# A change to a kernel

A Trainium2 kernel in raw Bass. Each change is traced through the code before it is run; then its result is given, and at the end why.

## The inputs

From the reference program:

~~~python
kernel_name = 'mk_flamingo_gated_d4_seqx_r8_6d53f1'
~~~

The reference program's inputs, by name, type and shape:

~~~text
x: float32 [16, 256, 128]
ctx_1024: float32 [16, 64, 128]
mask_Bx1xSxS2_ik1: int32 [16, 1, 256, 64]
g_xattn: float32 [4]
g_ffn: float32 [4]
L0_xattn_WQ: float32 [16, 128, 64]
L0_xattn_WK: float32 [16, 128, 64]
L0_xattn_WV: float32 [16, 128, 64]
L0_xattn_WO: float32 [1024, 128]
L0_ffn_weight: float32 [128, 128]
L0_ffn_bias: float32 [128]
L0_ffn_delta_w: float32 [128, 4]
L0_ffn_delta_act: float32 [1]
L1_xattn_Wv: float32 [8, 8]
L1_xattn_Wk: float32 [8, 8]
L1_xattn_Wq: float32 [8, 8]
L1_ffn_proj: float32 [128, 16]
L1_ffn_C1: float32 [16, 64]
L1_ffn_Win1: float32 [129, 64]
L1_ffn_Wout1: float32 [512, 64]
L1_ffn_C2: float32 [16, 64]
L1_ffn_Win2: float32 [513, 64]
L1_ffn_Wout2: float32 [128, 64]
L2_xattn_w_sim: float32 [384]
L2_xattn_b_sim: float32 [1]
L2_xattn_W_qv: float32 [512, 128]
L2_xattn_b_qv: float32 [128]
L2_ffn_input_ids: int32 [2, 64]
L2_ffn_gate_w: float32 [16, 128]
L2_ffn_gate_b: float32 [16]
L2_ffn_w13: float32 [16, 128, 128]
L2_ffn_w2: float32 [16, 128, 64]
L2_ffn_w13_s: float32 [128, 128]
L2_ffn_w2_s: float32 [128, 64]
L3_xattn_Wq: float32 [128, 128]
L3_xattn_bq: float32 [128]
L3_xattn_Wk: float32 [128, 128]
L3_xattn_bk: float32 [128]
L3_xattn_Wv: float32 [128, 128]
L3_xattn_bv: float32 [128]
L3_xattn_Wp: float32 [128, 128]
L3_xattn_bp: float32 [128]
L3_ffn_Wg: float32 [128, 8]
L3_ffn_W_in: float32 [8, 128, 512]
L3_ffn_W_out: float32 [8, 256, 128]
~~~

## The kernel

This version passes the check below. Parts that the changes do not touch are left out, as marked.

~~~python
import concourse.bass as bass
from concourse import mybir
from contextlib import ExitStack
class Steps:
    def __init__(self, eng, sem):
        self.eng, self.sem, self.n, self.base = eng, sem, 0, 0
    def __call__(self, ins):
        ins.then_inc(self.sem, 1)
        self.n += 1
        self.eng.wait_ge(self.sem, self.base + self.n)
    def loop(self, start, end, per, body):
        before = self.n
# ... lines 13 to 17 left out
def flamingo_stack(nc, A, out):
    f32, bf16, i32, u32 = mybir.dt.float32, mybir.dt.bfloat16, mybir.dt.int32, mybir.dt.uint32
    ALU, ACT, AX = mybir.AluOpType, mybir.ActivationFunctionType, mybir.AxisListType
    MUL, ADD, SUB, MAX, MIN = ALU.mult, ALU.add, ALU.subtract, ALU.max, ALU.min
    ds = bass.ds
    B, S, D, T = 16, 256, 128, 64
    NT = B * S // 128
    H, HD = 16, D // 16
    TPG = 4
    NG = NT // TPG
# ... lines 28 to 31 left out
    E1 = 16
# ... lines 33 to 38 left out
    with ctx:
# ... lines 40 to 48 left out
        mean, rstd = sb("mean", [128, NT]), sb("rstd", [128, NT])
        lnt = sb("lnt", [128, 4, NT])
# ... lines 51 to 54 left out
        probsT = att[:, 2 * HT:4 * HT].rearrange("p (j n) -> p j n", j=2)
        vals = sb("vals", [128, 8, 128])
# ... lines 57 to 62 stand in the diff
        y = sb("y", [128, 2, D])
        tg = sb("tg", [128, 8])
        ident = sb("ident", [128, 128])
# ... lines 66 to 71 left out
        msplit, msplitT = sb("msplit", [128, 2, 128], bf16), sb("msplitT", [128, S], bf16)
        head8 = sb("head8", [128, H // 2])
        causal = sb("causal", [2 * T, 128], bf16)
        ones = sb("ones", [1, 128])
        warm = sb("warm", [1, 8])
# ... lines 77 to 86 left out
        lg = sb("lg", [128, NT, E1])
        kconst = sb("kconst", [128, 3, E1])
        gateb = sb("gateb", [128, NE2])
        psum = ctx.enter_context(nc.psum_tensor("bank", [128, 8 * 512], f32))
        bank = [psum[:, 512 * i:512 * (i + 1)] for i in range(8)]
# ... lines 92 to 96 left out
        ln_var, ln_root = sem("ln_var"), sem("ln_root")
        tables_done, pool_set = sem("tables_done"), sem("pool_set")
        kernel0_mm, kernel0_evac = sem("kernel0_mm"), sem("kernel0_evac")
        g_built, stats_ready = sem("g_built"), sem("stats_ready")
# ... lines 101 to 110 left out
        class Narrow:
            def __init__(self):
                self.xn, self.xT, self.xT_evac = sem("n_xn"), sem("n_xT"), sem("n_xT_evac")
                self.nat, self.free, self.split = sem("n_nat"), sem("n_free"), sem("n_split")
                self.nmT, self.nmT_evac = sem("n_nmT"), sem("n_nmT_evac")
# ... lines 116 to 121 left out
        class Front:
            def __init__(self):
                self.xn, self.xT, self.xT_evac = sem("front_xn"), sem("front_xT"), sem("front_xT_evac")
                self.lg, self.lg_evac = sem("front_lg"), sem("front_lg_evac")
        att_sems, narrow = Att(), Narrow()
        front_sems = Front()
# ... lines 128 to 136 left out
        ent_delta, ent_sqrt, routed, r_xn = sem("ent_delta"), sem("ent_sqrt"), sem("routed"), sem("r_xn")
# ... lines 138 to 141 left out
        m = type("L2Attention", (), {name: sem(f"m_{name}") for name in (
            "g2", "rb", "rb_evac", "u", "u_evac", "xn", "xT", "xT_evac", "s", "max", "sub", "exp", "normed", "pT", "pT_evac",
            "hq", "prod", "mT", "peak", "ew", "scaled", "eT", "wt", "hc", "hc_read", "w", "o", "o_read")})
        e = type("Experts", (), {name: sem(f"e_{name}") for name in (
# ... lines 146 to 157 stand in the diff
        LOADS = ((0, 1, 0, 4), (0, 1, 4, 10), (1, 2, 0, 10), (2, 4, 0, 10), (4, 8, 0, 10))
        LOAD_OF = (0, 1, 1, 2, 2, 2) + (3,) * 6 + (4,) * 12
# ... lines 160 to 181 left out
        xnT_all = big_b[:, 0:NT * 128]
        proj1, win1, wout1T = late(128, E1), late(128, 2, R1), late(128, 2, 128)
# ... lines 184 to 202 left out
        u2, g2, rb = scratch(big_a, 12288, 128, NG, D), scratch(big_a, 14336, 128, B * T), scratch(big_a, 6144, 96, B * T)
        rb3, w2x = big_a[0:96, 15360:15360 + B * T // 2].bitcast(bf16), scratch(big_a, 15872, 128, 3, 32)
# ... lines 205 to 221 left out
        outs3 = nc.dram_tensor("expert_outs", (TOP3 * B * S, D), f32).ap()
# ... lines 223 to 248 left out
        SETTLED, FIRST_NORMED, FIRST_SIMILAR = NT - TPG, 3 * TPG, 5 * TPG
# ... lines 250 to 345 left out
        def _(pe):
# ... lines 347 to 394 left out
            def attention0(s, G):
# ... lines 396 to 475 left out
                for b in range(B):
# ... lines 477 to 496 left out
                    pe.wait_ge(s.normed, 2 * b + 2)
# ... lines 498 to 509 left out
            def narrow_attention(L, s, G, down2=None):
# ... lines 511 to 513 left out
                def to_features(b):
                    pe.wait_ge(s.xn, t0 + b + 1)
                    if b and not wide:
                        pe.wait_ge(s.xT_evac, t0 + b)
# ... lines 518 to 521 left out
                    if b == 2 and wide:
                        pe.wait_ge(e.o_read, NG)
# ... lines 524 to 529 stand in the diff
                    dst = bank[7][:, S:2 * S] if b < 2 else bank[6][:, 0:S]
                    nc.tensor.matmul(dst, wblk[:, 1], xnT[:, b % 2, 0:S], start=True, stop=True).then_inc(s.q, 1)
                def natural(b, j):
                    pe.wait_ge(s.q_evac if wide else s.xT_evac, b + 1)
                    if b or j:
                        pe.wait_ge(s.free, 2 * t0 + 2 * b + j)
                    if b and j == 0 and wide:
                        pe.wait_ge(s.nmT_evac, t0 + b)
# ... lines 538 to 549 left out
                def turned(b):
# ... lines 551 to 555 left out
                    for c in range(2):
                        for i in range(4):
                            rows_i, at = slice(32 * i, 32 * i + 32), 256 * (i % 2) + 128 * c
# ... lines 559 to 566 left out
                def maxima_transposes(b):
                    pe.wait_ge(s.split, t0 + b + 1)
                    if not wide:
                        pe.wait_ge(s.xT_evac, min(b + 2, B))
# ... lines 571 to 576 stand in the diff
                    for c in range(2):
                        for i in range(4):
                            rows_i = slice(32 * i, 32 * i + 8)
                            mm = nc.tensor.matmul(bank[i][:, c * S:(c + 1) * S], sel[rows_i, c * 128:(c + 1) * 128],
                                                  msplitT[rows_i, :], start=False, stop=True, skip_group_check=True)
# ... lines 582 to 734 left out
            def quantised_ffn():
# ... lines 736 to 745 left out
                def attention_scores():
# ... lines 747 to 755 left out
                    mm.then_inc(narrow.nat, 1)
# ... lines 757 to 778 left out
            def mumoe(features_s, similarities):
                def gate_transposes(g):
                    pe.wait_ge(r_a4, g + 1)
                    for j in range(TPG):
# ... lines 783 to 805 stand in the diff
                                              start=True, stop=True)
                    mm.then_inc(front_sems.lg, 1)
                def rank1(g):
                    nc.tensor.matmul(bank[3][:, :], win1.rearrange("p k r -> p (k r)"), xnT_all[:, ds(g * GW, GW)],
                                     start=True, stop=True).then_inc(r_z1, 1)
                def gates(g, first=False):
# ... lines 812 to 814 left out
                    for k in range(2):
                        rows_k = slice(32 * k, 32 * k + E1)
# ... lines 817 to 840 left out
                def turn(g, first=False, second=False, last=False):
# ... lines 842 to 852 left out
                    if first:
                        logits(NG - 1)
                    if not last:
# ... lines 856 to 873 stand in the diff
                        warm_array(5, 0)
                rank1(0)
                gate_transposes(0)
                gates(0, first=True)
                warm_array(9, 0)
# ... lines 879 to 884 left out
            def similarity_steps():
                def features(g):
                    pe.wait_ge(m.xn, g + 1)
                    for j in range(TPG):
                        mm = nc.tensor.transpose(bank[0][:, j * 128:(j + 1) * 128], xn[:, g % 2, j], ident[:, :])
                    mm.then_inc(m.xT, 1)
                def similarities(g):
                    pe.wait_ge(m.xT_evac, g + 1)
                    if g:
                        pe.wait_ge(m.sub, g)
                    for j in range(TPG):
                        place, at = 2 * (j % 2) + j // 2, (2 * g + j // 2) * T
# ... lines 897 to 986 left out
            def warm_array(n, at):
                for _ in range(n):
                    nc.tensor.matmul(bank[at][:, :], identb[:, :], negI[:, :], start=True, stop=True)
# ... lines 990 to 1005 left out
                def features(g):
                    pe.wait_ge(front_sems.xn, F2S["xn"] + g + 1)
                    if g:
                        pe.wait_ge(e.cT_evac, g)
                    else:
                        pe.wait_ge(keys_evac, 2 * H + 8)
                    for j in range(TPG):
                        mm = nc.tensor.transpose(bank[7][:, j * 128:(j + 1) * 128], xn[:, g % 2, j], ident[:, :])
                    mm.then_inc(front_sems.xT, 1)
                def logits(g):
                    pe.wait_ge(front_sems.xT_evac, F2S["xT_evac"] + g + 1)
                    for j in range(TPG):
                        t = TPG * g + j
                        mm = nc.tensor.matmul(bank[7][:, j * NE2:(j + 1) * NE2], xnT_all[:, t * 128:(t + 1) * 128], gatewT,
                                              start=True, stop=True)
                    mm.then_inc(front_sems.lg, 1)
# ... lines 1022 to 1067 left out
            def experts3():
                chunks = CHUNKS3
                def features(q):
                    ex, i, n = chunks[q]
                    pe.wait_ge(k3.normed, q + 1)
                    if q:
                        pe.wait_ge(m.xT_evac, T3 + q)
                    for j in range(n):
                        mm = nc.tensor.transpose(bank[0][:, j * 128:(j + 1) * 128], xs[:, ex, i + j, 0:D], ident[:, :])
                    mm.then_inc(m.xT, 1)
# ... lines 1078 to 1110 left out
            attention0(att_sems, g0)
            pe.wait_ge(layer_done, 1)
# ... lines 1113 to 1119 stand in the diff
            pe.wait_ge(dma_w[1], 4 * 16)
            pe.wait_ge(dma_blk, 32)
            down2 = experts2(similarity_turns)
            pe.wait_ge(g_built, 2 * B)
            narrow_attention(3, narrow, g3, down2)
# ... lines 1125 to 1129 left out
        def _(act):
            def fold_weights():
                for n in range(0, 8, 2):
                    act.wait_ge(kernel0_mm, n + 1)
                    act.wait_ge(kernel0_evac, n)
                    src = bank[n][:, :]
                    if n < 4:
                        nc.scalar.copy(wqkT[:, 4 * n:4 * n + 4], src.rearrange("p (h d) -> p h d", h=4)).then_inc(kernel0_evac, 1)
                    else:
                        m = 2 * (n - 4)
                        for par in range(2):
                            cp = nc.scalar.copy(wvo[:, par, m:m + 2],
                                                src.rearrange("p (c q d) -> p c q d", c=2, q=2)[:, :, par])
                        cp.then_inc(kernel0_evac, 1)
# ... lines 1144 to 1156 left out
            def ffn_norms(g):
# ... lines 1158 to 1160 left out
                for j in range(TPG):
                    t = TPG * g + j
                    ins = nc.scalar.activation(unrounded[:, g % 2, j], x[:, t], ACT.Identity, bias=lnt[:, 2, t:t + 1],
                                               scale=rstd[:, t:t + 1])
# ... lines 1165 to 1177 left out
                def norms(b):
                    act.wait_ge(s.ready, 1 if 2 * b < TPG else 2)
                    if b:
                        act.wait_ge(s.xT, b)
                    for j in range(2):
                        t = 2 * b + j
                        ins = nc.scalar.activation(xn[:, 0, j], x[:, t], ACT.Identity, bias=lnt[:, 2, t:t + 1],
                                                   scale=rstd[:, t:t + 1])
                    ins.then_inc(s.xn, 1)
                def feature_evac(b):
                    act.wait_ge(s.xT, b + 1)
                    nc.scalar.copy(xnT[:, 0, 0:S], bank[6][:, 0:S]).then_inc(s.xT_evac, 1)
# ... lines 1190 to 1254 left out
            def narrow_attention(L, s, scale):
# ... lines 1256 to 1263 stand in the diff
                                         bias=colb[:, COL_BQ:COL_BQ + 1]).then_inc(s.q_evac, 1)
# ... lines 1265 to 1271 stand in the diff
                        nc.scalar.activation(pT[:, 2 * half:2 * half + 2].rearrange("p i c s -> p (i c s)"),
                                             psum[:, 1024 * half:1024 * (half + 1)], ACT.Exp, scale=scale).then_inc(s.exp, 1)
                def output_evac(b):
                    act.wait_ge(s.o, t0 + b + 1)
                    nc.scalar.copy(oF.rearrange("p c s -> p (c s)"), bank[7]).then_inc(s.o_evac, 1)
                def turned_evac(b):
                    act.wait_ge(s.yT, b + 1)
                    nc.scalar.copy(xnT[:, 1, S:2 * S], bank[6][:, S:2 * S]).then_inc(s.yT_evac, 1)
# ... lines 1280 to 1304 left out
            def similarity_row():
                for n in range(2):
                    act.wait_ge(m.rb, n + 1)
                    nc.scalar.activation(rb[:, n * 512:(n + 1) * 512], bank[3 + n][0:96, :], ACT.Identity,
                                         bias=colb[0:96, COL_BSIM:COL_BSIM + 1]).then_inc(m.rb_evac, 1)
# ... lines 1310 to 1313 left out
            def quantised_ffn():
# ... lines 1315 to 1320 left out
                nc.scalar.copy(xnT[:, 0], bank[0][:, :]).then_inc(q_xT_evac, 1)
                act.wait_ge(narrow.xT, 1)
                nc.scalar.copy(xnT[:, 1, 0:S], bank[6][:, 0:S]).then_inc(narrow.xT_evac, 1)
# ... lines 1324 to 1329 stand in the diff
                def rank_gates(g, k):
# ... lines 1331 to 1341 stand in the diff
                    tiles = slice(q * NT // 4, (q + 1) * NT // 4)
                    act.wait_ge(ent_delta, q + 1)
                    nc.scalar.activation(et2[:, tiles], et1[:, tiles], ACT.Sqrt).then_inc(ent_sqrt, 1)
                def turn(g, first=False, last=False):
# ... lines 1346 to 1358 left out
                    if first:
# ... lines 1360 to 1373 stand in the diff
                delta_roots(1)
                turn(0, first=True)
# ... lines 1376 to 1382 left out
            def layer3_keys(n):
                act.wait_ge(keys_mm, (5, 7)[n])
                nc.scalar.activation(khat[:, n * 512:(n + 1) * 512], bank[(5, 7)[n]][:, :], ACT.Identity,
                                     bias=colb[:, COL_BK:COL_BK + 1]).then_inc(keys_evac, 1)
            def layer3_gates():
                act.wait_ge(keys_mm, 6)
                nc.scalar.copy(wg3, bank[4][:, 0:NE3])
                nc.scalar.copy(wp3T.rearrange("p k d -> p (k d)"), bank[4][:, 128:384]).then_inc(keys_evac, 1)
            def layer3_products():
                act.wait_ge(keys_mm, 8)
                act.wait_ge(tables_done, 1)
                nc.scalar.activation(wp3x[:, D:PX + NE3], bank[7][:, 0:2 * NE3], ACT.Copy, scale=tg[:, 3:4]).then_inc(keys_evac, 1)
            def similar_features(g):
                act.wait_ge(m.xT, g + 1)
                nc.scalar.copy(xnT[:, g % 2], bank[0][:, :]).then_inc(m.xT_evac, 1)
# ... lines 1398 to 1416 left out
            def experts2():
                def features(g):
                    act.wait_ge(front_sems.xT, F2S["xT"] + g + 1)
                    nc.scalar.copy(xnT_all[:, g * GW:(g + 1) * GW], bank[7][:, :]).then_inc(front_sems.xT_evac, 1)
                def scores(g):
                    act.wait_ge(front_sems.lg, F2S["lg"] + g + 1)
# ... lines 1423 to 1447 left out
            def experts3():
                chunks = CHUNKS3
                def norms(q):
                    ex, i, n = chunks[q]
                    act.wait_ge(k3.root, LOAD_OF[q])
                    for j in range(i, i + n):
                        ins = nc.scalar.activation(xs[:, ex, j, 0:D], xs[:, ex, j, 0:D], ACT.Identity,
                                                   bias=slot_shift[:, ex, j:j + 1], scale=slot_root[:, ex, j:j + 1])
                    ins.then_inc(k3.normed, 1)
                def features(q):
                    w = chunks[q][2] * 128
                    act.wait_ge(m.xT, T3 + q + 1)
                    if q > 1:
                        act.wait_ge(e.h, e3["h"] + 2 * q - 2)
                    nc.scalar.copy(xsT[:, q % 2, 0:w], bank[0][:, 0:w]).then_inc(m.xT_evac, 1)
# ... lines 1463 to 1481 left out
                for g in range(NG):
                    act.wait_ge(dma_span[RETURN_OF[g]], 16 + 16 * TOP3)
                    for k in (0, 1) if g in SCALED_GROUPS else (1,):
                        for t in range(TPG * g, TPG * g + TPG):
# ... lines 1486 to 1495 stand in the diff
            attention0(att_sems)
# ... lines 1497 to 1503 stand in the diff
            narrow_attention(3, narrow, HD ** -0.5)
            experts3()
        @block.gpsimd
        def _(pool):
            step = Steps(pool, pool_step)
            def spread_keys(G):
                with pool.Fori(0, B) as b:
# ... lines 1511 to 1516 stand in the diff
                    pool.wait_ge(stats_ready, 8)
                for b in range(1 if n == 1 else 0, B):
                    if b > 1:
                        pool.wait_ge(s.xT, t0 + b - 1)
                    elif n == 1:
# ... lines 1522 to 1527 stand in the diff
                        t = 2 * b + j
                        ins = nc.gpsimd.tensor_scalar(xn[:, b % 2, j], x[:, t], mean[:, t:t + 1], rstd[:, t:t + 1], SUB, MUL)
                    ins.then_inc(s.xn, 1)
                    if n == 2:
                        pool.wait_ge(s.xn, t0 + b + 1)
# ... lines 1533 to 1539 left out
            def similarity_keys():
                step(nc.gpsimd.memset(w2x, 0.0))
                nc.gpsimd.tensor_copy(w2x[:, :, 0:1], colb[:, COL_W2:COL_W2 + 1].unsqueeze(1).broadcast_to([128, 3, 1])) \
# ... lines 1543 to 1554 stand in the diff
                step(tt(spread, ve, vo, ADD))
                step(ts(spread, spread, 1.0 / D, LN_EPS, MUL, ADD))
                step(tt(square, apart, apart, MUL))
                step(ts(square, square, 0.25, None, MUL))
                step(tt(v, spread, square, ADD))
                step(ts(r.bitcast(i32), v.bitcast(i32), -0.5, float(0x5f3759df), MUL, ADD))
                for _ in range(3):
                    step(tt(apart, r, r, MUL))
# ... lines 1563 to 1570 stand in the diff
                nc.gpsimd.tensor_tensor(blocks, blocks, qsc[:, g % 2, 2, :].unsqueeze(2).broadcast_to([128, 16, 32]),
                                        MUL).then_inc(q_done, 1)
            def rescaled(g):
                pool.wait_ge(q_rounded, 2 * g + 2)
                blocks = [v.rearrange("p j (n k) -> p (j n) k", k=32) for v in (unrounded[:, g % 2], xn[:, 1])]
# ... lines 1576 to 1595 left out
            def quantised_ffn():
                rescaled(NG - 2)
                pool.wait_ge(att_sems.ready, readied(NG - 1))
                for j in range(2):
                    ins = nc.gpsimd.tensor_scalar(xn[:, 0, j], x[:, j], mean[:, j:j + 1], rstd[:, j:j + 1], SUB, MUL)
                ins.then_inc(narrow.xn, 1)
                unscaled(NG - 1)
                rescaled(NG - 1)
            def mumoe():
# ... lines 1605 to 1613 stand in the diff
                    ins.then_inc(r_xn, 1)
                def squares(q):
# ... lines 1616 to 1622 left out
                def gates(g):
                    tiles = slice(TPG * g, TPG * g + TPG)
                    if g:
                        pool.wait_ge(r_aT, g)
                    nc.gpsimd.tensor_tensor(a4.rearrange("p j (k e) -> p j k e", k=4)[:, :, 0:2, 0:E1],
# ... lines 1628 to 1635 stand in the diff
                gates(1)
                for q in range(1, 4):
# ... lines 1638 to 1657 stand in the diff
                    if TPG * g == FIRST_SIMILAR:
                        pool.wait_ge(stats_ready, 5)
                    for j in range(TPG):
                        t = TPG * g + j
                        ins = nc.gpsimd.tensor_scalar(xn[:, g % 2, j], x[:, t], mean[:, t:t + 1], rstd[:, t:t + 1], SUB, MUL)
                    ins.then_inc(m.xn, 1)
            def norms_and_keys():
                def norms(g):
                    if g > 1:
                        pool.wait_ge(front_sems.xT, F2S["xT"] + g - 1)
                    for j in range(TPG):
                        t = TPG * g + j
                        ins = nc.gpsimd.tensor_scalar(xn[:, g % 2, j], x[:, t], mean[:, t:t + 1], rstd[:, t:t + 1], SUB, MUL)
                    ins.then_inc(front_sems.xn, 1)
# ... lines 1672 to 1675 left out
                pool.wait_ge(stats_ready, 6)
# ... lines 1677 to 1682 left out
                for g in range(2, NG):
                    keys(2 * g - 4)
                    keys(2 * g - 3)
                    if TPG * g == FIRST_NORMED:
                        pool.wait_ge(stats_ready, 7)
# ... lines 1688 to 1711 left out
            def from_slots():
                for q, (ex, start, n) in enumerate(CHUNKS3):
                    pool.wait_ge(e.o_read, e3["o_read"] + q + 1)
                    pool.wait_ge(k3.numbered, LOAD_OF[q] + 1)
                    for i in range(start, start + n):
                        nc.gpsimd.indirect_dma_start(
                            outs3, bass.IndirectOffsetOnAxis(numbers3[:, ex, i:i + 1].bitcast(u32), 0), xs[:, ex, i, 0:D], None,
                            bounds_check=TOP3 * B * S - 1, oob_is_err=False).then_inc(dma_slots, 16)
            pool.wait_ge(dma_const, 26 * 16)
            pool.wait_ge(keys_evac, 2 * H + 4)
            blank_rows()
            spread_keys(g1)
# ... lines 1724 to 1730 stand in the diff
            norms_and_keys()
            pool.wait_ge(dma_w[0], len(early) * 16)
            step(nc.gpsimd.tensor_scalar(pbias3[:, :], pbias3[:, :], tg[:, 3:4], None, MUL))
            attention_norms(2, narrow)
# ... lines 1735 to 1738 left out
        def _(dve):
# ... lines 1740 to 1744 left out
            def fold_weights():
                for n in range(1, 8, 2):
                    dve.wait_ge(kernel0_mm, n + 1)
                    dve.wait_ge(kernel0_evac, n)
                    src = bank[n][:, :]
                    if n < 4:
                        nc.vector.tensor_copy(wqkT[:, 4 * n:4 * n + 4], src.rearrange("p (h d) -> p h d", h=4)).then_inc(kernel0_evac, 1)
                    else:
                        m = 2 * (n - 4)
                        for par in range(2):
                            cp = nc.vector.tensor_copy(wvo[:, par, m:m + 2],
                                                       src.rearrange("p (c q d) -> p c q d", c=2, q=2)[:, :, par])
                        cp.then_inc(kernel0_evac, 1)
# ... lines 1758 to 1762 left out
            def ln_statistics(n):
                me, ve, mo, vo = (stats[:, :, k] for k in (1, 2, 4, 5))
                step(tensor_tensor(lnt[:, 0], me, mo, SUB))
                step(tensor_tensor(mean[:, :], me, mo, ADD))
                step(tensor_scalar(mean[:, :], mean[:, :], 0.5, None, MUL))
                step(tensor_tensor(lnt[:, 1], ve, vo, ADD))
                step(stt(lnt[:, 2], lnt[:, 0], 0.25, lnt[:, 0], MUL, MUL))
                step(stt(lnt[:, 3], lnt[:, 1], 1.0 / D, lnt[:, 2], MUL, ADD))
                tensor_scalar(lnt[:, 3], lnt[:, 3], LN_EPS, None, ADD).then_inc(ln_var, 1)
                dve.wait_ge(ln_root, n - 1)
                inverse_root(rstd[:, :], lnt[:, 3], rstd[:, :], lnt[:, 0], lnt[:, 1])
# ... lines 1774 to 1792 left out
            def norm(dst, t):
                return tensor_scalar(dst, x[:, t], mean[:, ds(t, 1)], rstd[:, ds(t, 1)], SUB, MUL)
# ... lines 1795 to 2109 left out
            def quantised_ffn():
# ... lines 2111 to 2115 left out
                step(nc.vector.drain())
# ... lines 2117 to 2120 left out
                stt(lnt[:, 2, last], mean[:, last], -1.0, rstd[:, last], MUL, MUL).then_inc(att_sems.ready, 1)
# ... lines 2122 to 2131 left out
            class Entmax:
                def __init__(self, q):
# ... lines 2134 to 2136 left out
                    self.lg, self.zs, self.d, self.s1, self.s2, self.et1, self.et2, self.scan0, self.stats = (
                        v[:, tiles] for v in (lg, zs, dz, s1, s2, et1, et2, scan0, estats))
                    self.small = [small[:, n, tiles] for n in range(8)]
                    self.k, self.ik = (kconst[:, r].unsqueeze(1).broadcast_to([128, NT // 4, E1]) for r in range(2))
# ... lines 2141 to 2147 stand in the diff
                    (g, rg, _, _, _, dm, vs, _), (me, ve, mo, vo) = self.small, (self.stats[:, :, k] for k in (1, 2, 4, 5))
                    step(tensor_tensor(dm, me, mo, SUB))
                    step(tensor_tensor(vs, ve, vo, ADD))
                    step(tensor_tensor(dm, dm, dm, MUL))
                    step(stt(g, vs, 4.0 / E1, dm, MUL, ADD))
# ... lines 2153 to 2164 left out
                def deltas(self):
                    o, tt, flat = self, tensor_tensor, lambda v: v.rearrange("p t e -> p (t e)")
# ... lines 2167 to 2177 left out
                def thresholds(self):
                    o, sm, reduce, tt = self, self.small, nc.vector.tensor_reduce, tensor_tensor
                    dve.wait_ge(ent_sqrt, o.count)
                    step(tt(o.et1, o.s1, o.et2, SUB))
                    step(tt(o.et2, o.et1, o.d, ALU.is_le))
                    step(reduce(sm[2], o.et2, AX.X, ADD))
                    step(tt(o.et2, o.k, o.wide(sm[2]), ALU.is_equal))
                    step(tt(o.et2, o.et2, o.et1, MUL))
# ... lines 2186 to 2197 stand in the diff
                    stt(z1s, bank[3][:, :], colb[:, COL_IN1:COL_IN1 + 1], g1s, ADD, MUL).then_inc(r_z1s, 1)
                def rank2(g):
                    dve.wait_ge(r_z2, g + 1)
                    dve.wait_ge(r_g_evac, 2 * g + 2)
                    stt(z2s, bank[6][:, :], colb[:, COL_IN2:COL_IN2 + 1], g2s, ADD, MUL).then_inc(r_z2s, 1)
                def output(g):
# ... lines 2204 to 2211 stand in the diff
                quarter[0].sorted()
                quarter[0].deltas()
# ... lines 2214 to 2238 left out
                for g in range(4, NG):
                    output(g - 1)
                    if g == 5:
                        step(nc.vector.drain())
# ... lines 2243 to 2255 left out
            def similarity_attention(last_output):
                first, rest = slice(0, FIRST_NORMED), slice(FIRST_SIMILAR, NT)
# ... lines 2258 to 2353 left out
                    dve.wait_ge(front_sems.lg_evac, F2S["lg_evac"] + g + 1)
# ... lines 2355 to 2526 left out
            attention0(att_sems)
            nc.vector.drain().then_inc(layer_done, 1)
            dve.wait_ge(layer_done, 1)
            output0 = quantised_ffn()
# ... lines 2531 to 2537 stand in the diff
            narrow_attention(3, narrow, output2)
# ... lines 2539 to 2598 left out
~~~

## The check

Each version is built for the chip and then run in the instruction-level simulator with its race detector on. The run must end, and the outputs must be finite and agree with the reference within bounds. A version can fail by a data race, a semaphore race, a deadlock, NaN or inf, wrong values, a read of memory that it has not written, or a refusal by the build. The simulator fills memory that was never written with NaN and refuses most reads of bytes that still belong to an earlier tile.

## Change 1, to the kernel above

~~~diff
--- before.py
+++ after.py
@@ -57,6 +57,7 @@
         xn = sb("xn", [128, 2, TPG, D])
         xnT = sb("xnT", [128, 2, GW])
         lgT = xnT
+        ahead = [xn[:, k // 2, 2 + k % 2] for k in range(4)]
         wvo = sb("wvo", [128, 2, 8, D])
         nmax = sb("nmax", [128, 2, H])
         rsum = sb("rsum", [128, 2, 2 * H])
@@ -146,12 +147,13 @@
             "cT", "cT_evac", "h", "nonlinear", "used", "act", "down", "o", "o_read", "routed")})
         dma_gates, dma_gb = sem("dma_gates"), [sem(f"dma_gb{n}") for n in range(2)]
         dma_gb_first, FIRST2, SECOND2 = sem("dma_gb_first"), 2, 4
-        F2S = {"xn": 3, "xT": NG, "xT_evac": NG, "lg": NG, "lg_evac": NG}
+        AHEAD, FA = 2 * TPG, 2
+        F2S = {"xn": 3, "xT": NG - FA, "xT_evac": NG - FA, "lg": NG - FA, "lg_evac": NG - FA}
         k3 = type("L3Routing", (), {name: sem(f"k_{name}") for name in (
             "root", "marked", "ranks", "slots", "softmax", "scaled", "numbered", "normed", "added")})
         dma_fill, dma_slots, dma_span = sem("dma_fill"), sem("dma_slots"), [sem(f"dma_span{n}") for n in range(5)]
         e3 = {"h": 9 * NG, "nonlinear": 9 * NG, "act": 8 * NG, "o": 0, "o_read": NG}
-        T3, F3S = NG, {"xn": NG + 3, "xT": 2 * NG, "xT_evac": 2 * NG, "lg": 2 * NG}
+        T3, F3S = NG, {"xn": NG + 3, "xT": 2 * NG - FA, "xT_evac": 2 * NG - FA, "lg": 2 * NG - FA}
         dma_second = [sem(f"dma_second{n}") for n in range(2)]
         SLOTTED, RETURNED = 16 * NT, 16 * NT + 16 * NE3 * CAP3 // 128
         SPANS = ((0, 1), (1, 2), (2, 4), (4, 8))
@@ -524,6 +526,8 @@
                     dst = bank[7 if wide and b < 2 else 6]
                     for j in range(2):
                         mm = nc.tensor.transpose(dst[:, j * 128:(j + 1) * 128], xn[:, b % 2, j], ident[:, :])
+                    if b >= B - AHEAD and not wide:
+                        mm = nc.tensor.transpose(dst[:, 3 * 128:4 * 128], ahead[b % 4], ident[:, :])
                     mm.then_inc(s.xT, 1)
                 def queries(b):
                     pe.wait_ge(s.xT_evac, t0 + b + 1)
@@ -571,6 +575,10 @@
                     nmT = (bank[4][:, 0:128] if wide else bank[6][:, S:S + 128]).bitcast(bf16)
                     for j in range(2):
                         mm = nc.tensor.transpose(nmT[:, j * 128:(j + 1) * 128], msplit[:, j], identb[:, :])
+                    if not wide and b + 1 >= B - AHEAD and b + 1 < B:
+                        t = b + 1 - (B - AHEAD)
+                        mm = nc.tensor.matmul(bank[6][:, 3 * 128:3 * 128 + E1], xnT_all[:, t * 128:(t + 1) * 128], proj1,
+                                              start=True, stop=True)
                     mm.then_inc(s.nmT, 1)
                 def shift(b):
                     pe.wait_ge(s.nmT_evac, t0 + b + 1)
@@ -783,23 +791,26 @@
                         mm = nc.tensor.transpose(bank[0][:, j * 128:(j + 1) * 128], a4[:, j], ident[:, :])
                     mm.then_inc(r_aT, 1)
                 def features(g):
-                    if g in (0, 1, 2):
-                        pe.wait_ge(front_sems.xn, g + 1)
+                    if g == FA:
+                        pe.wait_ge(r_xn, 1)
+                    elif g < FA + 4:
+                        pe.wait_ge(front_sems.xn, g - FA)
                     else:
-                        pe.wait_ge(r_xn, g - 2)
-                    if g > 1:
-                        pe.wait_ge(front_sems.xT_evac, g - 1)
+                        pe.wait_ge(r_xn, g - FA - 2)
+                    if g > FA + 1:
+                        pe.wait_ge(front_sems.xT_evac, g - FA - 1)
                     at = 4 + g % 2 if g < NG - 1 else 7
                     for j in range(TPG):
-                        mm = nc.tensor.transpose(bank[at][:, j * 128:(j + 1) * 128], xn[:, g % 2, j], ident[:, :])
+                        src = ahead[j] if g == FA else xn[:, g % 2, j]
+                        mm = nc.tensor.transpose(bank[at][:, j * 128:(j + 1) * 128], src, ident[:, :])
                     mm.then_inc(front_sems.xT, 1)
                 def logits(g):
-                    pe.wait_ge(front_sems.xT_evac, g + 1)
-                    if g > 1:
-                        pe.wait_ge(front_sems.lg_evac, g - 1)
+                    pe.wait_ge(front_sems.xT_evac, g - FA + 1)
+                    if g > FA + 1:
+                        pe.wait_ge(front_sems.lg_evac, g - FA - 1)
                     at = 6 + g % 2 if g < NG - 1 else 6
                     if g == NG - 1:
-                        pe.wait_ge(front_sems.lg_evac, g)
+                        pe.wait_ge(front_sems.lg_evac, g - FA)
                     for j in range(TPG):
                         t = TPG * g + j
                         mm = nc.tensor.matmul(bank[at][:, j * E1:(j + 1) * E1], xnT_all[:, t * 128:(t + 1) * 128], proj1,
@@ -856,18 +867,14 @@
                         rank1(g + 1)
                         gates(g + 1)
                     if first:
-                        pe.wait_ge(front_sems.lg_evac, NG)
+                        pe.wait_ge(front_sems.lg_evac, NG - FA)
                     rank2(g, 0)
                     if last:
                         pe.wait_ge(r_g_evac, 2 * NG - 1)
                         pe.wait_ge(m.g2, 3)
                         similarities(0)
                     rank2(g, 1).then_inc(r_z2, 1)
-                features(0)
-                features(1)
-                logits(0)
-                logits(1)
-                for g in range(2, NG - 1):
+                for g in range(FA, NG - 1):
                     features(g)
                     logits(g)
                     if g < NG - 2:
@@ -1113,7 +1120,7 @@
             quantised_ffn()
             pe.wait_ge(g_built, B)
             narrow_attention(1, narrow, g1)
-            warm_array(24, 0)
+            warm_array(4, 0)
             pe.wait_ge(layer_done, 3)
             features_s, similarities, similarity_turns = similarity_steps()
             mumoe(features_s, similarities)
@@ -1256,8 +1263,11 @@
                 wide, t0 = L == 3, 0 if L == 1 else B
                 def feature_evac(b):
                     act.wait_ge(s.xT, t0 + b + 1)
-                    nc.scalar.copy(xnT[:, (b if wide else b + 1) % 2, 0:S],
-                                   bank[7 if wide and b < 2 else 6][:, 0:S]).then_inc(s.xT_evac, 1)
+                    cp = nc.scalar.copy(xnT[:, (b if wide else b + 1) % 2, 0:S], bank[7 if wide and b < 2 else 6][:, 0:S])
+                    if b >= B - AHEAD and not wide:
+                        t = b - (B - AHEAD)
+                        cp = nc.scalar.copy(xnT_all[:, t * 128:(t + 1) * 128], bank[6][:, 3 * 128:4 * 128])
+                    cp.then_inc(s.xT_evac, 1)
                 def query_evac(b):
                     act.wait_ge(s.q, b + 1)
                     nc.scalar.activation(qT[:, b % 2], bank[7][:, S:2 * S] if b < 2 else bank[6][:, 0:S], ACT.Identity,
@@ -1265,7 +1275,10 @@
                 def maxima_evac(b):
                     act.wait_ge(s.nmT, t0 + b + 1)
                     nmT = bank[4][:, 0:128] if wide else bank[6][:, S:S + 128]
-                    nc.scalar.copy(msplitT[:, :], nmT.bitcast(bf16)).then_inc(s.nmT_evac, 1)
+                    cp = nc.scalar.copy(msplitT[:, :], nmT.bitcast(bf16))
+                    if not wide and b + 1 >= B - AHEAD and b + 1 < B:
+                        cp = nc.scalar.copy(lg[:, b + 1 - (B - AHEAD), 0:E1], bank[6][:, 3 * 128:3 * 128 + E1])
+                    cp.then_inc(s.nmT_evac, 1)
                 def exponentials(b):
                     act.wait_ge(s.shifted, t0 + b + 1)
                     for half in range(2):
@@ -1324,6 +1337,13 @@
                 act.wait_ge(q_xT, turned_to(NG - 1))
                 nc.scalar.copy(xnT[:, 0], bank[0][:, :]).then_inc(q_xT_evac, 1)
             def mumoe(first_similar):
+                def norms(g):
+                    act.wait_ge(front_sems.xT, max(g - FA - 1, 1))
+                    for j in range(TPG):
+                        t = TPG * g + j
+                        ins = nc.scalar.activation(xn[:, g % 2, j], x[:, t], ACT.Identity, bias=lnt[:, 2, t:t + 1],
+                                                   scale=rstd[:, t:t + 1])
+                    ins.then_inc(front_sems.xn, 1)
                 def gate_evac(g):
                     act.wait_ge(r_aT, g + 1)
                     nc.scalar.copy(aT, bank[0][0:48, :]).then_inc(r_aT_evac, 1)
@@ -1331,11 +1351,11 @@
                     act.wait_ge(r_g, g + 1)
                     nc.scalar.copy((g1s, g2s)[k], bank[1 + k][:, :]).then_inc(r_g_evac, 1)
                 def feature_evac(g):
-                    act.wait_ge(front_sems.xT, g + 1)
+                    act.wait_ge(front_sems.xT, g - FA + 1)
                     nc.scalar.copy(xnT_all[:, g * GW:(g + 1) * GW], bank[4 + g % 2 if g < NG - 1 else 7][:, :]) \
                         .then_inc(front_sems.xT_evac, 1)
                 def logit_evac(g):
-                    act.wait_ge(front_sems.lg, g + 1)
+                    act.wait_ge(front_sems.lg, g - FA + 1)
                     nc.scalar.copy(lg[:, TPG * g:TPG * g + TPG, 0:E1], bank[6 + g % 2 if g < NG - 1 else 6][:, 0:TPG * E1]
                                    .rearrange("p (j e) -> p j e", j=TPG)).then_inc(front_sems.lg_evac, 1)
                 def delta_roots(q):
@@ -1360,14 +1380,16 @@
                         logit_evac(NG - 1)
                     if not last:
                         rank_gates(g + 1, 0)
-                feature_evac(0)
-                feature_evac(1)
-                logit_evac(0)
-                logit_evac(1)
-                for g in range(2, NG - 1):
+                nc.scalar.activation(warm[:, 2:3], ones[0:1, 0:1], ACT.Sqrt)
+                act.wait_ge(r_xn, 1)
+                norms(FA + 1)
+                norms(FA + 2)
+                for g in range(FA, NG - 1):
                     feature_evac(g)
                     logit_evac(g)
-                    if g == 4:
+                    if g == FA + 1:
+                        norms(FA + 3)
+                    if g == FA + 3:
                         delta_roots(0)
                 gate_evac(0)
                 rank_gates(0, 0)
@@ -1486,10 +1508,6 @@
                             row = yt[:, k, t * D:(t + 1) * D]
                             ins = nc.scalar.activation(row, row, ACT.Copy, scale=gate3[:, k, t:t + 1])
                     ins.then_inc(k3.scaled, 1)
-            def ln_roots(n):
-                nc.scalar.activation(warm[:, n:n + 1], ones[0:1, 0:1], ACT.Sqrt)
-                act.wait_ge(ln_var, n - 1)
-                nc.scalar.activation(rstd[:, :], lnt[:, 3], ACT.Sqrt).then_inc(ln_root, 1)
             fold_weights()
             act.wait_ge(dma_const, 26 * 16)
             nc.scalar.activation(tg[:, :], tg[:, :], ACT.Tanh).then_inc(tables_done, 1)
@@ -1497,7 +1515,6 @@
             quantised_ffn()
             narrow_attention(1, narrow, D ** -0.5)
             act.wait_ge(layer_done, 3)
-            ln_roots(2)
             mumoe(lambda: similar_features(0))
             similarity_attention()
             experts2()
@@ -1511,6 +1528,17 @@
                     nc.gpsimd.tensor_tensor(G[:, ds(b, 1), :].rearrange("p a (h t) -> p (a h) t", h=H // 2),
                                             khat[:, ds(b * T, T)].unsqueeze(1).broadcast_to([128, H // 2, T]),
                                             head8[:, :].unsqueeze(2).broadcast_to([128, H // 2, T]), MUL).then_inc(g_built, 1)
+            def similarity_rows():
+                pool.wait_ge(m.rb_evac, 2)
+                for k in range(3):
+                    rows_k = slice(32 * k, 32 * k + 32)
+                    mid = nc.gpsimd.tensor_scalar(rb[rows_k], rb[rows_k], ident[rows_k, 32 * k:32 * k + 1], None, MUL)
+                    step(mid)
+                    for n in range(k + 1):
+                        step(nc.gpsimd.tensor_copy(rb3[rows_k], rb[rows_k]))
+                        if n < k:
+                            step(nc.gpsimd.tensor_tensor(rb[rows_k], rb[rows_k], rb3[rows_k], SUB))
+                pool.drain().then_inc(m.g2, 1)
             def attention_norms(n, s):
                 t0 = (n - 1) * B
                 if n == 2:
@@ -1522,6 +1550,16 @@
                         pool.wait_ge(q_xT, turned_to(NG - 1))
                     if n == 1 and 2 * b == 2 * TPG:
                         pool.wait_ge(stats_ready, 1)
+                    if n == 1 and b == 4:
+                        similarity_rows()
+                    if n == 1 and b in (B - AHEAD, B - AHEAD + TPG):
+                        first = b - (B - AHEAD)
+                        pool.wait_ge(s.split, first // 2 + 5)
+                        moments_and_roots(slice(first, first + TPG))
+                    if n == 1 and b >= B - AHEAD:
+                        if b - TPG >= B - AHEAD:
+                            pool.wait_ge(s.xT, b - TPG + 1)
+                        norm_ahead(b - (B - AHEAD), ahead[b % 4])
                     if 2 * b == SETTLED:
                         pool.wait_ge(stats_ready, (2, 9)[n - 1])
                     for j in range(2):
@@ -1543,12 +1581,10 @@
                     .then_inc(m.g2, 1)
                 nc.gpsimd.tensor_scalar(g2, ctxT[:, :], colb[:, COL_W3:COL_W3 + 1], colb[:, COL_W1:COL_W1 + 1],
                                         MUL, ADD).then_inc(m.g2, 1)
-            def statistics0(g):
-                tiles = slice(TPG * g, TPG * g + TPG)
+            def moments_and_roots(tiles):
                 me, ve, mo, vo = (stats[:, tiles, k] for k in (1, 2, 4, 5))
                 apart, spread, square, v = (lnt[:, k, tiles] for k in range(4))
                 mu, r, tt, ts = mean[:, tiles], rstd[:, tiles], nc.gpsimd.tensor_tensor, nc.gpsimd.tensor_scalar
-                pool.wait_ge(att_sems.normed, 4 * g + 5)
                 step(tt(apart, me, mo, SUB))
                 step(tt(mu, me, mo, ADD))
                 step(ts(mu, mu, 0.5, None, MUL))
@@ -1563,8 +1599,15 @@
                     step(tt(apart, apart, v, MUL))
                     step(ts(apart, apart, -0.5, 1.5, MUL, ADD))
                     step(tt(r, r, apart, MUL))
-                step(tt(square, mu, r, MUL))
-                ts(square, square, -1.0, None, MUL).then_inc(att_sems.ready, 1)
+            def statistics0(g):
+                tiles = slice(TPG * g, TPG * g + TPG)
+                shift = lnt[:, 2, tiles]
+                pool.wait_ge(att_sems.normed, 4 * g + 5)
+                moments_and_roots(tiles)
+                step(nc.gpsimd.tensor_tensor(shift, mean[:, tiles], rstd[:, tiles], MUL))
+                nc.gpsimd.tensor_scalar(shift, shift, -1.0, None, MUL).then_inc(att_sems.ready, 1)
+            def norm_ahead(t, dst):
+                return nc.gpsimd.tensor_scalar(dst, x[:, t], mean[:, t:t + 1], rstd[:, t:t + 1], SUB, MUL)
             def unscaled(g):
                 pool.wait_ge(q_rounded, 2 * g + 1)
                 blocks = unrounded[:, g % 2].rearrange("p j (n k) -> p (j n) k", k=32)
@@ -1605,9 +1648,8 @@
                 step(nc.gpsimd.memset(a4, 0.0))
                 step(nc.gpsimd.memset(scan0, 1.0))
                 nc.gpsimd.memset(scan0[:, :, 0:1], 0.0).then_inc(pool_set, 1)
-                pool.wait_ge(stats_ready, 3)
                 def norms(g):
-                    pool.wait_ge(front_sems.xT, g - 1)
+                    pool.wait_ge(front_sems.xT, g - FA - 1)
                     for j in range(TPG):
                         t = TPG * g + j
                         ins = nc.gpsimd.tensor_scalar(xn[:, g % 2, j], x[:, t], mean[:, t:t + 1], rstd[:, t:t + 1], SUB, MUL)
@@ -1628,8 +1670,8 @@
                                             dz[:, tiles].unsqueeze(2).broadcast_to([128, TPG, 2, E1]),
                                             small[:, 1, tiles].unsqueeze(2).unsqueeze(3).broadcast_to([128, TPG, 2, E1]),
                                             MUL).then_inc(r_a4, 1)
-                for g in range(3, NG - 1):
-                    norms(g)
+                moments_and_roots(slice(6 * TPG, NT))
+                norms(NG - 2)
                 squares(0)
                 gates(0)
                 norms(NG - 1)
@@ -1638,20 +1680,9 @@
                     squares(q)
                     gates(2 * q)
                     gates(2 * q + 1)
-            def similarity_rows():
-                pool.wait_ge(m.rb_evac, 2)
-                for k in range(3):
-                    rows_k = slice(32 * k, 32 * k + 32)
-                    mid = nc.gpsimd.tensor_scalar(rb[rows_k], rb[rows_k], ident[rows_k, 32 * k:32 * k + 1], None, MUL)
-                    step(mid)
-                    for n in range(k + 1):
-                        step(nc.gpsimd.tensor_copy(rb3[rows_k], rb[rows_k]))
-                        if n < k:
-                            step(nc.gpsimd.tensor_tensor(rb[rows_k], rb[rows_k], rb3[rows_k], SUB))
-                pool.drain().then_inc(m.g2, 1)
             def similarity_norms():
                 pool.wait_ge(stats_ready, 4)
-                pool.wait_ge(front_sems.xT, NG)
+                pool.wait_ge(front_sems.xT, NG - FA)
                 for g in range(NG):
                     if g > 1:
                         pool.wait_ge(m.hc, g - 1)
@@ -1724,7 +1755,15 @@
             attention0(att_sems)
             quantised_ffn()
             attention_norms(1, narrow)
-            similarity_rows()
+            pool.wait_ge(narrow.split, 15)
+            middle, shift = slice(2 * TPG, 6 * TPG), lnt[:, 2, 2 * TPG:6 * TPG]
+            moments_and_roots(middle)
+            step(nc.gpsimd.tensor_tensor(shift, mean[:, middle], rstd[:, middle], MUL))
+            step(nc.gpsimd.tensor_scalar(shift, shift, -1.0, None, MUL))
+            pool.wait_ge(narrow.xT, B)
+            for j in range(TPG):
+                ins = norm_ahead(2 * TPG + j, ahead[j])
+            ins.then_inc(r_xn, 1)
             pool.wait_ge(layer_done, 3)
             mumoe()
             similarity_norms()
@@ -2141,7 +2180,10 @@
                 def wide(self, v):
                     return v.unsqueeze(2).broadcast_to([128, NT // 4, E1])
                 def variances(self):
-                    dve.wait_ge(front_sems.lg_evac, 2 * self.count)
+                    if self.count == 1:
+                        dve.wait_ge(narrow.nmT_evac, B - 1)
+                    else:
+                        dve.wait_ge(front_sems.lg_evac, 2 * self.count - FA)
                     for t in self.tiles:
                         ins = nc.vector.bn_stats(estats[:, t], lg[:, t])
                     step(ins)
@@ -2186,12 +2228,6 @@
                     step(reduce(sm[3], o.et2, AX.X, ADD))
                     tt(sm[4], sm[3], o.zs[:, :, 0], ADD).then_inc(routed, 1)
             def mumoe():
-                def norms(g):
-                    if g > 1:
-                        dve.wait_ge(front_sems.xT, g - 1)
-                    for j in range(TPG):
-                        ins = norm(xn[:, g % 2, j], TPG * g + j)
-                    ins.then_inc(front_sems.xn, 1)
                 def rank1(g):
                     dve.wait_ge(r_z1, g + 1)
                     dve.wait_ge(r_g_evac, 2 * g + 1)
@@ -2204,8 +2240,6 @@
                     dve.wait_ge(r_o, g + 1)
                     residual(3, TPG * g, bank[7][:, :], r_o_read, g + 1, tiles=TPG)
                 settled = slice(0, FIRST_SIMILAR)
-                for g in range(3):
-                    norms(g)
                 step(nc.vector.memset(colb[R1:128, COL_IN2:COL_IN2 + 1], 0.0))
                 quarter = [Entmax(q) for q in range(4)]
                 quarter[0].variances()
@@ -2531,7 +2565,6 @@
             narrow_attention(1, narrow, output0)
             nc.vector.drain().then_inc(layer_done, 1)
             dve.wait_ge(layer_done, 3)
-            ln_statistics(2)
             nc.vector.drain().then_inc(stats_ready, 1)
             output1 = mumoe()
             output2 = experts2(similarity_attention(output1))
~~~

### Trace

1. Hunks in order.
- `ahead`: four [128, D] views, xn[:, 0..1, 2..3].
- `AHEAD = 8, FA = 2`; the `F2S` bases drop by FA for xT, xT_evac, lg, lg_evac, the `F3S` bases for xT, xT_evac, lg.
- PE `to_features`: an extra transpose into bank 6 columns 384:512 for narrow b >= 8.
- PE `maxima_transposes`: a logits matmul into bank 6 columns 384:400, with proj1.
- PE mumoe: features and logits start at g = 2; waits renumbered.
- PE: `warm_array` 24 becomes 4.
- ACT `feature_evac` and `maxima_evac`: extra copies into xnT_all and lg.
- ACT mumoe: new `norms`; renumbered waits; `ln_roots` removed, its Sqrt warm-up kept.
- Pool: `similarity_rows` moves to b == 4; `moments_and_roots` and `norm_ahead` are split out; middle tiles and ahead tiles 8..11 come after the loop; mumoe computes tiles 24..31.
- DVE: `variances` has a new wait; `norms` and `ln_statistics(2)` are removed.

2. Who writes `ahead` before it is read? Pool at b = 8 writes ahead[0], then xn[:, 0, 0:2], and only the last instruction increments s.xn, to 9. PE `to_features(8)` waits for xn >= 9. Each Q7 core serves its own 16 partitions in order, and the increment needs all eight cores. At b = 12 `pool.wait_ge(s.xT, b - TPG + 1)` is 9, so the transpose of tile 0 has completed. At b = 15 it is 12. The narrow norms use j = 0, 1 only, so the views are disjoint. The FFN's use of xn half 1 is behind `pool.wait_ge(q_xT, turned_to(NG - 1))`, before b = 8.

3. Are the layer-2 statistics of tiles 0..7 ready? At b = 8 first = 0, wait split >= 5; at b = 12 first = 4, wait 7. Tiles 0..3 are batches 0 and 1; split 5 is batch 4's. Tiles 4..7 are batches 2 and 3; split 7 is batch 6's. The last wait of 15 covers tiles 8..23, through batch 11. All three lag by three batches. Whether DVE finishes residual and bn_stats of batch n before split(n + 3) lies in left-out lines. The wait cannot starve: split(4) needs xn(4), already issued, and `maxima_transposes(7)`, which needs xT_evac 9, is not a prerequisite of split(4).

4. Does Pool overwrite mean or rstd still needed by layer 1? Tiles 0..7 were read by Pool's own norms at b = 0..3. Tiles 8..23 are rewritten after b = 15 has been issued and behind `pool.wait_ge(narrow.split, 15)`; those readers are Pool instructions of batches 4 to 11, and split 15 follows Pool's own norms of batch 14, so they are complete by then. Tiles 24..31 wait for `layer_done, 3` and then `moments_and_roots(slice(6 * TPG, NT))`. Every tile obtains a second-layer mean and rstd, so removing `ln_statistics(2)` leaves no hole: 0..7, 8..23, 24..31.

5. ACT `norms` additionally reads lnt[:, 2] as a shift. It handles g = 3, 4, 5, tiles 12..23. Pool writes the shift for 8..23 with steps and then increments r_xn to 1; ACT executes `act.wait_ge(r_xn, 1)`. Pool handles g = 6, 7 with mean and rstd, needing no shift.

6. PSUM bank 6 in the narrow pass. Columns 0:256 hold features, nmT occupies 256:384 viewed as bf16, and the addition takes 384:512. For b = 8, ACT copies features and then 384:512, with xT_evac on the second copy. PE `maxima_transposes(7)` waits `min(b + 2, B)` = 9, so columns 384:400 and xnT_all tile 0 are ready for overwrite and read. It writes nmT and then logits with t = 0. ACT copies both, incrementing on the last. For b = 14, t = 7 and the wait is 16. For b = 15 the logits branch is off. Tile t always equals the features just evacuated.

7. Can `to_features(b + 2)` hit bank 6 while ACT reads the logits? features(b + 1) precedes maxima(b) by its wait, and `shift(b)` waits for `nmT_evac >= t0 + b + 1`. That count now fires after the logits copy. Whether features(b + 2) is placed after shift(b) is in left-out lines, but the old nmT read in this bank needed the same protection and the signal covers the new read too. `start=True` clears bits in bank 6 only; no accumulation is visible there, and shift accumulates in banks 0..3.

8. Is `turned_evac`, which reads bank 6 columns 256:512, active in the narrow pass? It waits `s.yT, b + 1` with no t0, as the wide-only `query_evac` does, which points to layer 3. The calling line is left out.

9. mumoe by hand. features(2): r_xn 1, src ahead[0..3] holding tiles 8..11, xT becomes 1. ACT norms(3) waits max(0, 1) = 1, norms(4) 1; the 1 protects the ahead views in both halves. features(3) needs xn 1; features(4) xn 2 and xT_evac 1; features(5) xn 3 and xT_evac 2. norms(5) follows logit_evac(3) and waits xT 2, features(3)'s read of half 1. Pool norms(6) waits xT 3, making r_xn 2; norms(7) waits xT 4, making it 3. features(6) waits r_xn 2, features(7) r_xn 3. No cycle: norms(5) precedes the only place, features(5), that needs it.

10. logits(2) waits xT_evac 1; logits(4) also waits lg_evac 1, bank 6 again. logits(7) waits lg_evac 5, through g = 6. Totals are six for xT, xT_evac, lg, lg_evac, equal to NG - FA; front xn is 3 from ACT. Then `F2S` has 3 and 6, `F3S` 11 and 14. The first turn waits lg_evac 6. `similarity_norms` waits xT 6. All agree.

11. DVE quarter 0 takes lg tiles 0..7: tile 7 comes from maxima(14), nmT_evac 15, which is `B - 1`. Quarter 1 waits 4 - 2 = 2, groups 2 and 3; quarter 3 waits 6. `delta_roots(0)` at g == 5 depends on quarter 0 only.

12. proj1 is now read by PE during layer 1, from b = 7. It is `late(128, E1)`; its DMA and PE's wait for it are left out. Nothing in the diff adds a wait, so an earlier read without one would be a race. The printed calls between `quantised_ffn()` and `mumoe` show no DMA wait for it either, though the bodies are hidden. Similarly xnT_all is big_b[:, 0:4096]; ACT now writes columns 0:1024 during the pass, and what else lives there is not printed.

13. `similarity_rows` at b == 4 waits `m.rb_evac, 2`. The ACT and PE call sites of the row are left out. Its matmuls use banks 3 and 4, and narrow scores occupy banks 0..3, which suggests a place before the loop; if it came after the loop, Pool would never supply xn(4). rb3 at big_a 15360 is written earlier as well; what else occupies it then is not printed. m.g2 still totals 3 from one engine.

14. Operand rules: the new Pool work touches SBUF only; ACT copies fp32 PSUM into SBUF; the transpose and matmul outputs fit bank 6. Removing ln_var and ln_root users takes both the wait and the increment, `ln_roots(2)` with `ln_statistics(2)`. stats_ready keeps its drain increment, so later thresholds hold.

15. No printed line shows a fault. The counts, the view reuse and the per-tile coverage all close. The riskiest new access is PE's early read of xnT_all tile and proj1 in bank 6's logits; the xnT_all half closes on `pe.wait_ge(s.xT_evac, min(b + 2, B))`, while proj1's load is unseen. The forecast is a pass, with a data race over proj1 or a big-buffer alias as the main alternative.

Verdict before the run: it passes the check (chance of passing: 71 in 100).

### Result

The version passed the check. It also gave the right result on a Trainium2 chip.

## Why change 1 passed

A near version deadlocked:

~~~text
DeadlockException: Deadlock detected!
simulate(): machine quiescent with 29 timeline(s) still parked — deadlock:
  core 0 I-10367: parked on SemWait { wait: SyncWait { sync_type: semaphore, id: 184, ant_name: Some("r_z1"), wait_mode: sem_ge_imm, wait_value: Some(1), wait_reg: None }, receive_overhead_ns: 11 }
  core 0 I-129: parked on SemWait { wait: SyncWait { sync_type: semaphore, id: 221, ant_name: Some("e_cT_evac"), wait_mode: sem_ge_imm, wait_value: Some(1), wait_reg: None }, receive_overhead_ns: 0 }
[cut]
~~~

From that version to this one (the hunks that bear on the fault; 3 others are left out):

~~~diff
--- before.py
+++ after.py
@@ -792,5 +792,10 @@
                     mm.then_inc(r_aT, 1)
                 def features(g):
-                    pe.wait_ge(r_xn, g - FA + 1)
+                    if g == FA:
+                        pe.wait_ge(r_xn, 1)
+                    elif g < FA + 4:
+                        pe.wait_ge(front_sems.xn, g - FA)
+                    else:
+                        pe.wait_ge(r_xn, g - FA - 2)
                     if g > FA + 1:
                         pe.wait_ge(front_sems.xT_evac, g - FA - 1)
@@ -1333,4 +1338,11 @@
                 nc.scalar.copy(xnT[:, 0], bank[0][:, :]).then_inc(q_xT_evac, 1)
             def mumoe(first_similar):
+                def norms(g):
+                    act.wait_ge(front_sems.xT, max(g - FA - 1, 1))
+                    for j in range(TPG):
+                        t = TPG * g + j
+                        ins = nc.scalar.activation(xn[:, g % 2, j], x[:, t], ACT.Identity, bias=lnt[:, 2, t:t + 1],
+                                                   scale=rstd[:, t:t + 1])
+                    ins.then_inc(front_sems.xn, 1)
                 def gate_evac(g):
                     act.wait_ge(r_aT, g + 1)
@@ -1370,8 +1382,13 @@
                         rank_gates(g + 1, 0)
                 nc.scalar.activation(warm[:, 2:3], ones[0:1, 0:1], ACT.Sqrt)
+                act.wait_ge(r_xn, 1)
+                norms(FA + 1)
+                norms(FA + 2)
                 for g in range(FA, NG - 1):
                     feature_evac(g)
                     logit_evac(g)
                     if g == FA + 1:
+                        norms(FA + 3)
+                    if g == FA + 3:
                         delta_roots(0)
                 gate_evac(0)
@@ -1654,12 +1671,10 @@
                                             small[:, 1, tiles].unsqueeze(2).unsqueeze(3).broadcast_to([128, TPG, 2, E1]),
                                             MUL).then_inc(r_a4, 1)
-                norms(3)
-                norms(4)
+                moments_and_roots(slice(6 * TPG, NT))
+                norms(NG - 2)
                 squares(0)
                 gates(0)
-                moments_and_roots(slice(6 * TPG, NT))
+                norms(NG - 1)
                 gates(1)
-                for g in range(5, NG):
-                    norms(g)
                 for q in range(1, 4):
                     squares(q)
~~~

The easiest place to break was the order on Pool. `gates(1)` waits `r_aT` >= 1, and PE gives that increment in `gate_transposes(0)`, which stands after its loop `for g in range(FA, NG - 1)`, that is features 2 to 6. So nothing that loop needs may sit behind `gates(1)` on Pool.

In the near version Pool normalised groups 3 and 4 and ran `norms(5)` onward only after `gates(1)`. PE's `features(5)` waited `r_xn` >= 4. The ahead tiles, `norms(3)` and `norms(4)` give 3. Pool therefore waits for `r_aT`, PE for `r_xn`. `rank1(0)`, which increments `r_z1`, follows the same loop, so the message's wait on `r_z1` >= 1 fits. The wait on `e_cT_evac` is likely downstream. The cut message does not show the pair itself.

Here ACT normalises groups 3, 4 and 5, and `features(3..5)` wait `front_sems.xn` 1 to 3. Pool runs `norms(NG - 2)` before `gates(0)` and `norms(NG - 1)` before `gates(1)`. `norms(7)` needs `xT` >= 4, which `features(5)` gives without Pool's gates. The deciding rule comes from the code: a wait blocks everything behind it on its queue.

The trace in hindsight. The forecast was right. Step 9 decided it: its counts hold, 3 from ACT and `r_xn` 1, 2, 3. Its "No cycle" is true, but it argues only through `norms(5)` and never sets Pool's `gates(1)` wait on `r_aT` against `norms(6)` and `norms(7)`, the very order that the near version broke.
Step 4 is false at "read by Pool's own norms at b = 0..3": for n == 1 the loop starts at b = 1, and batch 0 is normalised in Pool's `quantised_ffn`. Its conclusion stands: the engine is the same, and Pool's wait for `s.split` >= 5 before the rewrite follows its own norms of batch 4, so it covers batch 0's read too.
Steps 3, 7, 8, 12 and 13 rested on left-out lines: DVE's lag, PE's order, `turned_evac`, the load of proj1 and aliases, the site of the similarity row. The pass settles these for the checker, and the chip run gave the right result.

To carry over. When normalisation work moves between engines or past a gate step, list for each wait on the moved queue what the signalling engine must first finish, and check that none of it stands behind that wait.
